# A change to a kernel

A Trainium2 kernel in raw Bass. Each change is traced through the code before it is run; then its result is given, and at the end why.

## The inputs

From the reference program:

~~~python
kernel_name = 'mk_conv_preact_d4_conv_nchw64_r2_b1ac08'
~~~

The reference program's inputs, by name, type and shape:

~~~text
x: float32 [32, 32, 56, 56]
L0_conv_W: float32 [56, 56]
L1_conv_spatial_weight: float32 [25]
L2_conv_w: float32 [1, 1, 3]
L3_conv_temperature: float32 [4, 1, 1]
L3_conv_w_qkv: float32 [160, 32]
L3_conv_w_dw3: float32 [160, 1, 3, 3]
L3_conv_w_dw5: float32 [160, 1, 5, 5]
L3_conv_w_dw7: float32 [160, 1, 7, 7]
L3_conv_w_fuse: float32 [160, 480]
L3_conv_b_fuse: float32 [160]
L3_conv_w_proj: float32 [32, 32]
~~~

## The kernel

This version passes the check below. Parts that the changes do not touch are left out, as marked.

~~~python
from contextlib import ExitStack
from itertools import chain
import numpy as np
import concourse.bass as bass
from concourse import mybir
B, C, H, W = 32, 32, 56, 56
N = H * W
P = 128
TB = P // C
T = B // TB
CS = C // 2
UB = P // CS
U = B // UB
# ... lines 14 to 26 left out
NP = 4
# ... lines 28 to 56 left out
def pair_views(buf, piece, unit):
    base, nb, sb, j0, ng, sg, w, d = piece
    u = unit
    if sg == 0:
        if sb == 0:
            lo = (base + j0) * u
            return buf[:, lo:lo + w * u], buf[:, lo + d * u:lo + (d + w) * u]
        r = buf[:, base * u:(base + nb * sb) * u].rearrange("p (b r) -> p b r", r=sb * u)
        return r[:, :, j0 * u:(j0 + w) * u], r[:, :, (j0 + d) * u:(j0 + d + w) * u]
    if sb == 0:
        r = buf[:, (base + j0) * u:(base + j0 + ng * sg) * u].rearrange(
            "p (g two k) -> p g two k", two=2, k=w * u)
        return r[:, :, 0, :], r[:, :, 1, :]
    r = buf[:, base * u:(base + nb * sb) * u].rearrange("p (b r) -> p b r", r=sb * u)
    r = r[:, :, j0 * u:(j0 + ng * sg) * u].rearrange("p b (g two k) -> p b g two k", two=2, k=w * u)
    return r[:, :, :, 0, :], r[:, :, :, 1, :]
def packed_view(buf, at, piece, unit):
    _, nb, sb, _, ng, sg, w, _ = piece
    r = buf[:, at * unit:(at + size(piece)) * unit]
    if sg == 0:
        return r if sb == 0 else r.rearrange("p (b k) -> p b k", b=nb)
    if sb == 0:
        return r.rearrange("p (g k) -> p g k", g=ng)
    return r.rearrange("p (b g k) -> p b g k", b=nb, g=ng)
def placed(stages):
    out, at = [], 0
    for pieces in stages:
        rows, here = [], 0
        for piece in pieces:
# ... lines 86 to 90 left out
def in_lots(stages):
    out = []
    for rows in stages:
        first, second = [], []
        for piece, at in rows:
            base, nb, sb, j0, ng, sg, w, d = piece
            if d == BIG or (sb == 0 and base == 0 and d == BIG // 2 and w == d and sg == BIG):
                for lo, hi, lot in ((0, 512, first), (512, 1024, second), (1024, w, first)):
                    if lo < hi:
                        lot.append(((base, nb, sb, j0 + lo, 1, 0, hi - lo, d), at + lo))
# ... lines 101 to 119 left out
    for (at, nb, sb, j0, ng, sg, w, d), _ in lot:
# ... lines 121 to 126 left out
BIG = 2048
ROW_NET, ROW_PAIRS = placed(network(N))
ROW_LOTS = in_lots([rows for _, rows, _ in ROW_NET])
LAST_LEVEL = next(q for q, (_, rows, _) in enumerate(ROW_NET) if rows[0][0][7] == BIG)
LOT_AT = [(0, max(sum(size(x) for x, _ in first) for first, _ in part))
          for part in (ROW_LOTS[:LAST_LEVEL], ROW_LOTS[LAST_LEVEL:])]
LOT_TMP = max(at + max(sum(size(x) for x, _ in second) for _, second in part)
              for (_, at), part in zip(LOT_AT, (ROW_LOTS[:LAST_LEVEL], ROW_LOTS[LAST_LEVEL:])))
for q, (first, second) in enumerate(ROW_LOTS):
    assert sum(size(x) for x, _ in first + second) == ROW_NET[q][2]
    assert not touched(first) & touched(second)
    if q and q != LAST_LEVEL:
        assert not touched(first) & touched(ROW_LOTS[q - 1][1])
IMG_NET, IMG_PAIRS = placed(network(H))
TMP = max(max(n for _, _, n in ROW_NET), W * max(n for _, _, n in IMG_NET))
# ... lines 142 to 144 left out
def program(nc, x, wdct_t, keep, ident_in, same_batch, same_head, shifts, sw, gate_w, temp,
# ... lines 146 to 149 left out
    with ctx:
        img = nc.dram_tensor("img", (2, B, N), f32).ap()
        ydct = nc.dram_tensor("ydct", (B, 2, N), f32).ap()
        x3d = nc.dram_tensor("x3d", (B * C, N), f32).ap()
# ... lines 154 to 163 stand in the diff
        x3_t = x3d.rearrange("(t p) n -> t p n", p=P)
        xpad_t = xpad.rearrange("(t p) n -> t p n", p=P)
# ... lines 166 to 168 left out
        def sb(name, shape, dt=f32):
            return ctx.enter_context(nc.sbuf_tensor(name, shape, dt))
# ... lines 171 to 189 left out
        def sem(name, scope=ctx):
            if name not in sems:
                sems[name] = scope.enter_context(nc.semaphore(name))
            return sems[name]
        round_done = sem("round_done")
        go = {n: sem("go_" + n) for n in ("pe", "act", "dve", "pool")}
        def end_round(eng, name):
            eng.drain().then_inc(round_done, 1)
            eng.wait_ge(go[name], 1)
            eng.sem_clear(go[name])
        def close_round(sp, used, names=("pe", "act", "dve", "pool")):
            sp.wait_ge(round_done, len(names))
            for s in used:
                sp.sem_clear(s)
            sp.sem_clear(round_done)
            for n in names:
                sp.sem_inc(go[n], 1)
# ... lines 207 to 212 left out
        s_const, s_rows, s_imgw, s_img, s_ydct = (sem(n, early) for n in (
            "s_const", "s_rows", "s_imgw", "s_img", "s_ydct"))
        s_chain, s_sq_in, s_sq_out = sem("s_chain", early), sem("s_sq_in", early), sem("s_sq_out", early)
        s_dct1, s_dct1c, s_dct2, s_dct2c = (sem(n, early) for n in ("s_dct1", "s_dct1c", "s_dct2", "s_dct2c"))
        s_taps, s_wmm, s_wcp = sem("s_taps", early), sem("s_wmm", early), sem("s_wcp", early)
        s_zero, s_norm = sem("s_zero", early), sem("s_norm", early)
# ... lines 219 to 272 left out
        def setup_vector(dve):
            done = [0]
            def link(ins):
                done[0] += 1
                ins.then_inc(s_chain, 1)
                dve.wait_ge(s_chain, done[0])
# ... lines 279 to 322 left out
            dve.wait_ge(s_chain, done[0])
# ... lines 324 to 369 left out
        a_x, a_y, a_st3, a_stp = sem("a_x", early), sem("a_y", early), sem("a_st3", early), sem("a_stp", early)
        a_ch, a_sqi, a_sqo, a_norm = sem("a_ch", early), sem("a_sqi", early), sem("a_sqo", early), sem("a_norm", early)
        a_sq, a_n2, a_n2e, a_nrm, a_nt = sem("a_sq", early), sem("a_n2", early), sem("a_n2e", early), sem("a_nrm", early), sem("a_nt", early)
        a_wide, a_rt, a_rni, a_sp = sem("a_wide", early), sem("a_rt", early), sem("a_rni", early), sem("a_sp", early)
        a_g0, a_q, a_pr, a_dot, a_s, a_g, a_acc, a_half = (sem(n, early) for n in (
            "a_g0", "a_q", "a_pr", "a_dot", "a_s", "a_g", "a_acc", "a_half"))
        a_yv, a_yc, a_e, a_x3, a_xp = sem("a_yv", early), sem("a_yc", early), sem("a_e", early), sem("a_x3", early), sem("a_xp", early)
# ... lines 377 to 403 left out
        a_init_done = sem("a_init")
# ... lines 405 to 425 left out
        class Chain:
            def __init__(self, dve):
                self.dve, self.done, self.norms = dve, 0, 0
            def link(self, ins):
                self.done += 1
                ins.then_inc(a_ch, 1)
                self.dve.wait_ge(a_ch, self.done)
# ... lines 433 to 444 left out
        def a_end_vector(chain, k):
# ... lines 446 to 465 left out
            chain.normalise(xpi, x).then_inc(a_xp, 1)
            yield
        def a_start_vector(chain, k):
# ... lines 469 to 477 left out
            chain.normalise(xi[k], x).then_inc(a_norm, 1)
# ... lines 479 to 647 left out
        def a_round_vector(dve, k, ends, starts):
            steps = Chain(dve)
            def beside():
# ... lines 651 to 665 left out
        b_in, b_out, b_mst = sem("b_in"), sem("b_out"), [sem(f"b_mst{i}") for i in range(4)]
        b_cp, b_mk, b_hi, b_xp = sem("b_cp"), sem("b_mk"), sem("b_hi"), sem("b_xp")
# ... lines 668 to 682 left out
        def b_sync(sp, u, beside, more):
            count = [0] * 4
            for d in range(2):
                for s, (at, _, n) in enumerate(IMG_NET):
                    q = d * SI + s
                    sp.wait_ge(b_mk, q + 1)
                    sp.dma_start(img_masks[2 * u + d, :, at * W:(at + n) * W], masks[:, q % 4, 0:n * W]).then_inc(b_mst[q % 4], 16)
                    count[q % 4] += 1
                    if q == 2:
                        sp.wait_ge(b_out, 16 * UB)
                    if q % 3 == 2:
                        next(beside, None)
                    if q == 5 and more is not None:
                        sp.wait_ge(b_cp, 1)
                        sp.sem_clear(b_in)
                        b_load(sp, more, bin_, b_in)
            sp.wait_ge(b_xp, 1)
            sp.sem_clear(b_out)
            for b in range(UB):
                sp.dma_start(xpad_u[u, b, 0:CS], bx[CS * b:CS * b + CS, :]).then_inc(b_out, 16)
            for _ in beside:
                pass
            for i in range(4):
                sp.wait_ge(b_mst[i], 16 * count[i])
            if more is None:
                sp.wait_ge(b_out, 16 * UB)
# ... lines 709 to 752 left out
        def b_vector(dve):
            for d in range(2):
                for s, (_, rows, _) in enumerate(IMG_NET):
# ... lines 756 to 762 left out
                    for piece, at in rows:
                        lo, hi = pair_views(src, piece, W)
                        last = nc.vector.tensor_tensor(packed_view(masks[:, q % 4, :], at, piece, W), lo, hi, ALU.is_gt)
                    last.then_inc(b_mk, 1)
                    for op, side in ((ALU.min, 0), (ALU.max, 1)):
                        for piece, at in rows:
                            lo, hi = pair_views(src, piece, W)
# ... lines 770 to 772 left out
        pay, vrow = [None, None], [None, None]
# ... lines 774 to 777 left out
        vtmp = take(st, TMP)
        WS_AT = st[0]
        SLOTS = 4
# ... lines 781 to 783 left out
        c_in, c_mm, c_ev = [sem("c_in0"), sem("c_in1")], sem("c_mm"), sem("c_ev")
        c_sems = [*c_in, c_mm, c_ev]
# ... lines 786 to 792 left out
        def c_sync(sp, t, chunks, pace):
            def load(i):
                at = CROWS * WP * chunks[i]
                for b in range(TB):
                    for j in range(4):
                        sp.dma_start(cx[i % 2][b][C * j:C * j + C].rearrange("p h w -> p (h w)"),
                                     xpad_tb[t, b, :, at + j:at + j + CSPAN]).then_inc(c_in[i % 2], 16)
            for i in range(2):
                load(i)
            for i in range(2, len(chunks)):
                for _ in range(NWD * pace):
                    yield
                sp.wait_ge(c_mm, NWD * (i - 1))
                load(i)
        def c_tensor(pe, chunks):
            n = 0
            for i in range(len(chunks)):
                pe.wait_ge(c_in[i % 2], 16 * 4 * TB * (i // 2 + 1))
                for w in range(NWD):
                    if n >= C_BANKS:
                        pe.wait_ge(c_ev, n + 1 - C_BANKS)
                    for g in range(NG):
                        y0, x0 = g // 2, 4 * (g % 2)
                        for b in range(TB):
                            last = nc.tensor.matmul(psum[C * b:C * b + C, n % C_BANKS, 0:CROWS * W],
                                                    wt[:, g, C * w:C * w + C],
                                                    cx[i % 2][b][:, y0:y0 + CROWS, x0:x0 + W], start=(g == 0),
                                                    stop=(g == NG - 1), tile_position=(0, C * b))
                    last.then_inc(c_mm, 1)
                    n += 1
        def c_scalar(act, b, chunks, pace, free=None):
            n = 0
            for _ in range(2 * pace):
                yield
            if free is not None:
                act.wait_ge(free, 16 * 2)
            for r in chunks:
                for w in range(NWD):
                    dst = vrow[b] if w == NP else word(b, w)
                    act.wait_ge(c_mm, n + 1)
                    nc.scalar.activation(dst[:, 448 * r:448 * r + 448], psum[:, n % C_BANKS, 0:448],
                                         ACT.Identity, bias=bias[:, w:w + 1]).then_inc(c_ev, 1)
                    n += 1
                    for _ in range(pace):
                        yield
        d_vcp, d_vlo, d_vhi, d_mk = sem("d_vcp"), sem("d_vlo"), sem("d_vhi"), sem("d_mk")
        d_cp, d_lo, d_hi = ([sem(f"d_{n}{k}") for k in range(2)] for n in ("cp", "lo", "hi"))
        d_mst = [sem(f"d_mst{i}") for i in range(4)]
        d_sems = [d_vcp, d_vlo, d_vhi, d_mk, *d_cp, *d_lo, *d_hi, *d_mst]
        pmask = psum[:, 4:8, :].rearrange("p k n -> p (k n)")
        d_mcp = sem("d_mcp")
        d_sems.append(d_mcp)
# ... lines 845 to 850 left out
        def bits(at, piece):
            return packed_view(pmask.bitcast(mybir.dt.uint32), at, piece, 1)
        def lot_rows(q, k):
            here = LOT_AT[q >= LAST_LEVEL][k]
            for piece, at in ROW_LOTS[q][k]:
                yield piece, at, here
                here += size(piece)
# ... lines 858 to 877 stand in the diff
                for piece, at in ROW_NET[q][1]:
                    last = nc.scalar.activation(packed_view(vtmp, at, piece, 1), pair_views(vrow[b], piece, 1)[0],
                                                ACT.Copy)
                last.then_inc(d_vcp, 1)
# ... lines 882 to 907 stand in the diff
                    dve.wait_ge(d_hi[0], q)
                    dve.wait_ge(d_hi[1], q)
                for piece, at in ROW_NET[q][1]:
                    last = nc.vector.tensor_tensor(packed_view(pmask, at, piece, 1),
                                                   packed_view(vtmp, at, piece, 1), pair_views(vrow[b], piece, 1)[1],
                                                   ALU.is_gt)
                last.then_inc(d_mk, 1)
            def lower_v(q):
                for piece, at in ROW_NET[q][1]:
                    lo, hi = pair_views(vrow[b], piece, 1)
                    last = nc.vector.tensor_tensor(lo, packed_view(vtmp, at, piece, 1), hi, ALU.min)
                last.then_inc(d_vlo, 1)
            def upper_v(q):
                dve.wait_ge(d_vlo, q + 1)
                for piece, at in ROW_NET[q][1]:
                    hi = pair_views(vrow[b], piece, 1)[1]
                    last = nc.vector.tensor_tensor(hi, packed_view(vtmp, at, piece, 1), hi, ALU.max)
                last.then_inc(d_vhi, 1)
            def lower(q, k):
# ... lines 927 to 929 left out
                for piece, at, _ in lot_rows(q, k):
                    lo, hi = pair_views(pay[b], piece, NP)
                    last = nc.vector.copy_predicated(lo, wide_mask(q, piece, at), hi)
                last.then_inc(d_lo[k], 1)
            def upper(q, k):
                dve.wait_ge(d_lo[k], q + 1)
                for piece, at, here in lot_rows(q, k):
                    hi = pair_views(pay[b], piece, NP)[1]
                    last = nc.vector.copy_predicated(hi, wide_mask(q, piece, at), packed_view(ptmp, here, piece, NP))
                last.then_inc(d_hi[k], 1)
            for s in range(SR):
# ... lines 941 to 943 left out
                next(beside, None)
                lower(s, 0)
                next(beside, None)
                upper(s, 0)
                next(beside, None)
# ... lines 949 to 976 stand in the diff
                    act.wait_ge(d_hi[0], q)
                for piece, at in ROW_NET[q][1]:
                    last = nc.scalar.activation(packed_view(stmp, at, piece, 1), pair_views(spos, piece, 1)[0],
                                                ACT.Copy)
                last.then_inc(d_cp[0], 1)
            act.wait_ge(s_pos, 1)
            keep(0)
            for s in range(SR):
                mask_copy(act, s)
                if s + 1 < SR:
                    keep(s + 1)
                for _ in range(SLOTS):
# ... lines 989 to 995 stand in the diff
                dve.wait_ge(d_vcp, q + 1)
                if q:
# ... lines 998 to 1013 stand in the diff
                dve.wait_ge(d_mcp, q + 1)
                for piece, at in rows:
                    lo, hi = pair_views(spos, piece, 1)
                    last = nc.vector.copy_predicated(lo, bits(at, piece), hi)
                last.then_inc(d_lo[0], 1)
                dve.wait_ge(d_lo[0], q + 1)
                for piece, at in rows:
                    hi = pair_views(spos, piece, 1)[1]
                    last = nc.vector.copy_predicated(hi, bits(at, piece),
                                                     packed_view(stmp, at, piece, 1))
# ... lines 1024 to 1047 stand in the diff
                if c >= 2:
# ... lines 1049 to 1055 stand in the diff
            leave(N // GC - 1)
# ... lines 1057 to 1064 stand in the diff
        E_NAMES = ("ssq", "rt", "rn", "sc", "tr", "trc", "a", "am", "ex", "p", "o", "oc", "st", "ch")
        es = {n: sem("e_" + n) for n in E_NAMES}
# ... lines 1067 to 1073 stand in the diff
        eqt = [take(st, NM * P).rearrange("p (k m) -> p k m", m=P) for _ in range(2)]
        eam = [take(st, NF * P) for _ in range(2)]
# ... lines 1076 to 1084 left out
        def pay_segment(b, a, i, f):
            if a == 0:
                return pay[b].rearrange("p (f n w) -> p f n w", f=NF, w=NP)[:, f, :, 2 * a + i]
            return pay[b].rearrange("p (n f w) -> p f n w", f=NF, w=NP)[:, f, :, 2 * a + i]
        def out1_segment(b, boxed, f):
            if boxed:
                return pay[b].rearrange("p (f n w) -> p f n w", f=NF, w=NP)[:, f, :, 0]
            return pay[b].rearrange("p (n f w) -> p f n w", f=NF, w=NP)[:, f, :, 0]
        class Pace:
            def __init__(self):
                self.at = 0
            def to(self, slot):
                while self.at < slot:
                    self.at += 1
                    yield
        def padded(steps, slots):
            at = 0
            for _ in steps:
                at += 1
                yield
# ... lines 1105 to 1114 stand in the diff
            act.wait_ge(h_ld, 16 * 2)
            return
            yield
        E_SLOTS = E_LAST + 4
        def e_sync(sp, t, e=es):
            pace = Pace()
            yield from pace.to(E_LAST)
            sp.wait_ge(e["oc"], 16)
            sp.dma_start(prod_t[t], eo).then_inc(e["st"], 16)
            sp.wait_ge(e["st"], 16)
        def e_scalar(act, b, e=es):
            pace = Pace()
# ... lines 1127 to 1149 left out
            for a in range(2):
                base = E_NEXT * a
                for n in range(2 * NF):
                    yield from pace.to(base + n)
# ... lines 1154 to 1160 left out
                yield from pace.to(base + E_ROOT)
                act.wait_ge(e["ssq"], 2 * NF * (a + 1))
                nc.scalar.activation(rt_c, ss_c, ACT.Sqrt).then_inc(e["rt"], 1)
                if a:
                    for n in range(8):
                        yield from pace.to(base + E_ROOT + n)
# ... lines 1167 to 1169 left out
                for n in range(2 * NF):
                    yield from pace.to(base + E_SCALE + n)
# ... lines 1172 to 1178 left out
                for g in range(len(K_GROUPS)):
                    yield from pace.to(base + E_TR + g)
                    keys(a, g)
                for f in range(2):
                    for g in range(2):
                        yield from pace.to(base + E_TR + len(K_GROUPS) + 2 * f + g)
# ... lines 1185 to 1199 left out
        def e_vector(dve, b, e=es):
            pace = Pace()
            done = [0]
            def link(ins):
                done[0] += 1
                ins.then_inc(e["ch"], 1)
                dve.wait_ge(e["ch"], done[0])
# ... lines 1207 to 1239 left out
        def e_tensor(pe, b, e=es):
# ... lines 1241 to 1297 left out
        f_st = [sem("f_st0"), sem("f_st1")]
        f_mld = [[sem(f"f_mld{w}{i}") for i in range(4)] for w in range(2)]
        f_cp = [sem("f_cp0"), sem("f_cp1")]
        f_lo = [sem("f_lo0"), sem("f_lo1")]
        f_hi = [sem("f_hi0"), sem("f_hi1")]
        f_x, f_add, f_turn = sem("f_x"), sem("f_add"), sem("f_turn")
# ... lines 1304 to 1320 left out
        def renew_masks(sp, w, stages, order):
            sp.wait_ge(f_hi[w], stages)
            for ld in f_mld[w]:
                sp.sem_clear(ld)
# ... lines 1325 to 1327 left out
        def back_scalar(act, net, unit, bufs, tmps, ready, q0=0):
            for i, (_, rows, _) in enumerate(reversed(net)):
                q = q0 + i
                for w in range(2):
# ... lines 1332 to 1335 left out
                    for piece, at in rows:
                        last = nc.scalar.activation(packed_view(tmps[w], at, piece, unit),
                                                    pair_views(bufs[w], piece, unit)[0], ACT.Copy)
                    last.then_inc(f_cp[w], 1)
        def back_vector(dve, net, unit, bufs, tmps, q0=0):
            for i, (_, rows, _) in enumerate(reversed(net)):
                q = q0 + i
                for w in range(2):
                    dve.wait_ge(f_cp[w], q + 1)
                    dve.wait_ge(f_mld[w][q % 4], 16 * (q // 4 + 1))
                    for piece, at in rows:
                        lo, hi = pair_views(bufs[w], piece, unit)
                        last = nc.vector.copy_predicated(lo, packed_view(fm[w][q % 4], at, piece, unit), hi)
                    last.then_inc(f_lo[w], 1)
                for w in range(2):
                    dve.wait_ge(f_lo[w], q + 1)
                    for piece, at in rows:
                        lo, hi = pair_views(bufs[w], piece, unit)
                        last = nc.vector.copy_predicated(hi, packed_view(fm[w][q % 4], at, piece, unit),
                                                         packed_view(tmps[w], at, piece, unit))
# ... lines 1356 to 1362 left out
        u_late = [pay[1][:, N * w:N * (w + 1)] for w in range(NP)]
        u_x3 = [*uws, vrow[1]]
        u_pr = [utmp[:, 0:N], utmp[:, N:2 * N]]
        u_ld, u_in = [sem(f"u_ld{w}") for w in range(NP)], sem("u_in")
        u_first_sems = [*u_ld, u_in]
        u_raw, u_mk = sem("u_raw"), sem("u_mk")
        u_cp, u_lo, u_hi = ([sem(f"u_{n}{k}") for k in range(2)] for n in ("cp", "lo", "hi"))
        u_mm, u_ev, u_add = sem("u_mm"), sem("u_ev"), sem("u_add")
        u_x, u_rst, u_ost = [sem(f"u_x{i}") for i in range(3)], [sem(f"u_rst{i}") for i in range(2)], sem("u_ost")
        u_sems = [*u_ld, u_in, u_raw, u_mk, *u_cp, *u_lo, *u_hi, u_mm, u_ev, u_add, *u_x, *u_rst, u_ost]
# ... lines 1373 to 1377 left out
        def u_first_sync(sp):
            pace = Pace()
            for w in range(NP):
                if w >= 2:
                    yield from pace.to(8 + 12 * w)
                    sp.wait_ge(u_in, w - 1)
                sp.dma_start(uws[w % 2], prod_t[U_TILES[0][w]]).then_inc(u_ld[w], 16)
        def u_first_scalar(act):
            pace = Pace()
            for w in range(NP):
# ... lines 1388 to 1403 stand in the diff
                        sp.dma_start(u_x3[w], x3_t[U_TILES[r][w]]).then_inc(u_x[w], 16)
                    if r == 0:
                        for w in range(NP):
                            sp.dma_start(u_late[w], prod_t[U_TILES[1][w]]).then_inc(u_ld[w], 16)
                    else:
                        g_load(sp, 0)
            for w in range(NP):
                sp.wait_ge(u_ev, 7 * (w + 1))
                for b in range(TB):
                    sp.dma_start(rd_t[U_TILES[r][w], b, 0:CS], u_pr[w % 2][C * b:C * b + CS, :]).then_inc(u_rst[w % 2], 16)
                sp.wait_ge(u_add, 7 * (w + 1))
                for b in range(TB):
                    sp.dma_start(out_t[U_TILES[r][w], b, CS:C], u_x3[w % 3][C * b + CS:C * b + C, :]).then_inc(u_ost, 16)
                if w == 0:
                    sp.wait_ge(u_ost, 16 * TB)
                    sp.dma_start(u_x3[0], x3_t[U_TILES[r][3]]).then_inc(u_x[0], 16)
            for i in range(2):
                sp.wait_ge(u_rst[i], 16 * 2 * TB)
            sp.wait_ge(u_ost, 16 * NP * TB)
# ... lines 1423 to 1429 stand in the diff
                    act.wait_ge(u_hi[0], i - 2)
                n = ROW_NET[SR - 1 - i][2]
                nc.scalar.activation(um[i % 3][:, 0:NP * n].rearrange("p (n w) -> p w n", w=NP), masks[:, :, 0:n],
                                     ACT.Copy).then_inc(u_mk, 1)
            def keep(i, k):
                q = SR - 1 - i
                if i:
                    act.wait_ge(u_hi[k], i)
                    if q == LAST_LEVEL - 1 or k == 0:
                        act.wait_ge(u_hi[1 - k], i)
                for piece, _, here in lot_rows(q, k):
                    last = nc.scalar.activation(packed_view(utmp, here, piece, NP), pair_views(uw, piece, NP)[0],
# ... lines 1442 to 1452 left out
            for i in range(SR):
                if i + 1 < SR:
                    keep(i + 1, 1)
                if i + 2 < SR:
# ... lines 1457 to 1463 stand in the diff
            for n in range(7 * NP):
                w, i = n // 7, n % 7
                act.wait_ge(u_mm, n + 1)
                if w >= 2 and i == 0:
                    act.wait_ge(u_rst[w % 2], 16 * TB)
# ... lines 1469 to 1475 stand in the diff
                    lo, hi = pair_views(uw, piece, NP)
                    mask = packed_view(um[i % 3], at, piece, NP)
                    if side:
                        last = nc.vector.copy_predicated(hi, mask, packed_view(utmp, here, piece, NP))
                    else:
                        last = nc.vector.copy_predicated(lo, mask, hi)
                return last
            for i in range(SR):
                dve.wait_ge(u_mk, i + 1)
                for k in (1, 0):
                    dve.wait_ge(u_cp[k], i + 1)
                    move(i, k, 0).then_inc(u_lo[k], 1)
# ... lines 1488 to 1493 stand in the diff
            for n in range(7 * NP):
                w, i = n // 7, n % 7
                if i == 0:
                    dve.wait_ge(u_x[w % 3], 16 * (w // 3 + 1))
                dve.wait_ge(u_ev, n + 1)
                c = slice(448 * i, 448 * i + 448)
                nc.vector.tensor_tensor(u_x3[w % 3][:, c], u_x3[w % 3][:, c], u_pr[w % 2][:, c],
                                        ALU.add).then_inc(u_add, 1)
# ... lines 1502 to 1510 left out
        g_ld = [sem("g_ld0"), sem("g_ld1")]
# ... lines 1512 to 1531 left out
        def g_sync(sp, r, more):
            for q, _ in enumerate(back_masks(sp, g_order(r))):
# ... lines 1534 to 1537 left out
                if q == 8 and more:
                    for w in range(2):
                        sp.wait_ge(f_turn, w + 1)
                        sp.sem_clear(g_ld[w])
# ... lines 1542 to 1548 left out
            for w in range(2):
                sp.wait_ge(f_st[w], 16 * UB)
                sp.sem_clear(f_st[w])
# ... lines 1552 to 1567 left out
        block = ctx.enter_context(nc.Block())
        GR = U // 2
# ... lines 1570 to 1576 stand in the diff
            close_round(sp, setup_sems)
            close_round(sp, [a_init_done])
            a_sync(sp, None, 0, 0)
            close_round(sp, a_sems)
            a_sync(sp, None, 1, 1)
            close_round(sp, a_sems)
            with sp.Fori(0, (T - 2) // 2) as i:
                for k in range(2):
                    a_sync(sp, i * 2 + k, i * 2 + k + 2, k)
                    close_round(sp, a_sems)
            for t in (T - 2, T - 1):
                a_sync(sp, t, None, t % 2)
# ... lines 1589 to 1612 stand in the diff
            with sp.Fori(0, GR - 1) as r:
                g_sync(sp, r, True)
                close_round(sp, f_sems)
            g_sync(sp, GR - 1, False)
            close_round(sp, f_sems + g_ld)
        @block.gpsimd
        def _(pool):
# ... lines 1620 to 1623 left out
            with pool.Fori(0, (T - 2) // 2):
# ... lines 1625 to 1627 left out
            end_round(pool, "pool")
            with pool.Fori(0, U):
# ... lines 1630 to 1639 stand in the diff
        @block.scalar
        def _(act):
# ... lines 1642 to 1647 left out
            with act.Fori(0, (T - 2) // 2):
                for k in (1, 0):
                    a_round_scalar(act, k, True, True)
            a_round_scalar(act, (T - 1) % 2, True, False)
            a_end_scalar(act)
            end_round(act, "act")
            b_scalar(act, iter(()))
            end_round(act, "act")
# ... lines 1656 to 1675 stand in the diff
            with act.Fori(0, GR):
                g_scalar(act)
                end_round(act, "act")
        @block.vector
        def _(dve):
# ... lines 1681 to 1688 left out
            with dve.Fori(0, (T - 2) // 2):
                for k in (1, 0):
                    a_round_vector(dve, k, True, True)
            a_round_vector(dve, (T - 1) % 2, True, False)
            for _ in a_end_vector(Chain(dve), (T - 1) % 2):
                pass
            end_round(dve, "dve")
# ... lines 1696 to 1714 stand in the diff
            with dve.Fori(0, GR):
                g_vector(dve)
                end_round(dve, "dve")
        @block.tensor
        def _(pe):
# ... lines 1720 to 1726 left out
            with pe.Fori(0, (T - 2) // 2):
# ... lines 1728 to 1731 left out
            end_round(pe, "pe")
            end_round(pe, "pe")
# ... lines 1734 to 1754 stand in the diff
            end_round(pe, "pe")
            with pe.Fori(0, GR):
                end_round(pe, "pe")
def kernel(**inputs):
    import concourse.bacc as _bacc
    from concourse.bass_utils import run_bass_kernel_spmd as _run
# ... lines 1761 to 1767 left out
    arrays = {
        "x": f["x"].reshape(B * C, N),
        "wdct_t": f["L0_conv_W"].T,
# ... lines 1771 to 1782 left out
        "fuse_t": f["L3_conv_w_fuse"].T,
        "bias_in": f["L3_conv_b_fuse"].reshape(O, 1),
        "proj_t": f["L3_conv_w_proj"].T,
# ... lines 1786 to 1788 left out
    for name, a in arrays.items():
        a = np.ascontiguousarray(a)
        given[f"in_{name}"] = a
        args.append(nc.dram_tensor(f"in_{name}", a.shape, mybir.dt.from_np(a.dtype), kind="ExternalInput").ap())
    args.append(nc.dram_tensor("out_0", (B * C, N), mybir.dt.float32, kind="ExternalOutput").ap())
# ... lines 1794 to 1796 left out
~~~

## The check

Each version is built for the chip and then run in the instruction-level simulator with its race detector on. The run must end, and the outputs must be finite and agree with the reference within bounds. A version can fail by a data race, a semaphore race, a deadlock, NaN or inf, wrong values, a read of memory that it has not written, or a refusal by the build. The simulator fills memory that was never written with NaN and refuses most reads of bytes that still belong to an earlier tile. The race detector takes semaphore waits and drains, with what follows from them, as order. Queue order serves between TensorE's matmuls and transposes, except in the row-tile case below; on another engine it does not order a compute instruction's write after an earlier compute instruction's read, whatever the distance. It also counts as data races, when nothing orders them, two engines on one PSUM bank and 32-partition quadrant, reads included; two matmuls from different row tiles of one tiling mode into one bank and quadrant; and two Pool instructions in which different Q7 cores both read or both write the same 16 partitions, the cores being counted from each operand's start partition. A wait on an engine's compute instruction covers its earlier compute instructions. Most reads of SBUF or PSUM bytes last written under another tensor's name are refused, padding included.

## Change 1, to the kernel above

~~~diff
--- before.py
+++ after.py
@@ -154,10 +154,11 @@
         xpad = nc.dram_tensor("xpad", (B * C, XPN), f32).ap()
         prodd = nc.dram_tensor("prodd", (B * C, N), f32).ap()
         rd = nc.dram_tensor("rd", (B * C, N), f32).ap()
-        payd = nc.dram_tensor("payd", (P * N, NP), f32).ap()
-        posd = nc.dram_tensor("posd", (P, N), mybir.dt.uint32).ap()
-        vsd = nc.dram_tensor("vsd", (P, N), f32).ap()
-        payq = nc.dram_tensor("payq", (P, N * NP), f32).ap()
+        NX = 2
+        payd = [nc.dram_tensor(f"payd{x}", (P * N, NP), f32).ap() for x in range(NX)]
+        posd = [nc.dram_tensor(f"posd{x}", (P, N), mybir.dt.uint32).ap() for x in range(NX)]
+        vsd = [nc.dram_tensor(f"vsd{x}", (P, N), f32).ap() for x in range(NX)]
+        payq = [nc.dram_tensor(f"payq{x}", (P, N * NP), f32).ap() for x in range(NX)]
         row_masks = nc.dram_tensor("row_masks", (T, P, ROW_PAIRS), u8).ap()
         img_masks = nc.dram_tensor("img_masks", (U * 2, P, IMG_PAIRS * W), u8).ap()
         x_t = x.rearrange("(t p) n -> t p n", p=P)
@@ -858,20 +859,20 @@
         def wide_mask(q, piece, at):
             n = size(piece)
             return pmask.bitcast(mybir.dt.uint32)[:, at:at + n].unsqueeze(2).to_broadcast([P, n, NP])
-        def d_sync(sp, t, beside):
+        def d_sync(sp, t, beside, slots=SLOTS):
             count = [0] * 4
             for q, (at, _, n) in enumerate(ROW_NET):
                 sp.wait_ge(d_mcp, q + 1)
                 sp.dma_start(row_masks[t, :, at:at + n], masks[:, q % 4, 0:n]).then_inc(d_mst[q % 4], 16)
                 count[q % 4] += 1
                 if q:
-                    for _ in range(SLOTS):
+                    for _ in range(slots):
                         next(beside, None)
             for _ in beside:
                 pass
             for i in range(4):
                 sp.wait_ge(d_mst[i], 16 * count[i])
-        def d_scalar(act, b, beside):
+        def d_scalar(act, b, beside, slots=SLOTS):
             def keep_v(q):
                 if q:
                     act.wait_ge(d_vhi, q)
@@ -882,26 +883,25 @@
             def keep_pay(q, k):
                 if q:
                     act.wait_ge(d_hi[k], q)
-                if q == LAST_LEVEL and k == 0:
-                    act.wait_ge(d_hi[1], q)
+                if q == LAST_LEVEL:
+                    act.wait_ge(d_hi[1 - k], q)
                 for piece, _, here in lot_rows(q, k):
                     last = nc.scalar.activation(packed_view(ptmp, here, piece, NP), pair_views(pay[b], piece, NP)[0],
                                                 ACT.Copy)
                 last.then_inc(d_cp[k], 1)
             keep_v(0)
             keep_pay(0, 0)
-            keep_pay(0, 1)
             for s in range(SR):
                 mask_copy(act, s)
+                keep_pay(s, 1)
                 if s + 1 < SR:
                     keep_v(s + 1)
                     keep_pay(s + 1, 0)
-                    keep_pay(s + 1, 1)
-                for _ in range(SLOTS):
+                for _ in range(slots):
                     next(beside, None)
             for _ in beside:
                 pass
-        def d_vector(dve, b, beside):
+        def d_vector(dve, b, beside, slots=SLOTS):
             def compare(q):
                 dve.wait_ge(d_vcp, q + 1)
                 if q:
@@ -949,28 +949,35 @@
                 lower(s, 1)
                 next(beside, None)
                 upper(s, 1)
+                for _ in range(4, slots):
+                    next(beside, None)
             for _ in beside:
                 pass
         s_pos, s_pay = sem("s_pos"), sem("s_pay")
-        p_st, p_ix, p_gat, p_out, p_done = (sem("p_st"), [sem(f"p_ix{k}") for k in range(2)], [sem(f"p_gat{k}") for k in range(2)],
+        p_st, p_ix, p_gat, p_out, p_done = ([sem(f"p_st{x}") for x in range(NX)], [sem(f"p_ix{k}") for k in range(2)], [sem(f"p_gat{k}") for k in range(2)],
                                             [sem(f"p_out{k}") for k in range(2)], sem("p_done"))
         GC = 49
         spos = ptmp[:, 0:N]
         stmp = ptmp[:, N:N + TMP]
-        upos = pay[0][:, 0:N].bitcast(mybir.dt.uint32)
+        upos = [pay[x][:, 0:N].bitcast(mybir.dt.uint32) for x in range(NX)]
         st = [WS_AT + 8448]
         gix = [take(st, GC).bitcast(mybir.dt.uint32) for _ in range(2)]
         gout = [take(st, GC * NP) for _ in range(2)]
-        def s_sync(sp, t, beside):
-            sp.dma_start(payd.rearrange("(p n) w -> p (n w)", p=P), pay[0]).then_inc(s_pay, 16)
+        def p_store(sp, x):
+            sp.dma_start(posd[x], upos[x]).then_inc(p_st[x], 16)
+            sp.dma_start(vsd[x], vrow[x]).then_inc(p_st[x], 16)
+        def s_sync(sp, t, x, beside):
+            if x:
+                p_store(sp, x - 1)
+            sp.dma_start(payd[x].rearrange("(p n) w -> p (n w)", p=P), pay[x]).then_inc(s_pay, 16)
             d_sync(sp, t, beside)
             sp.wait_ge(s_pay, 16)
-        def s_scalar(act, beside):
+        def s_scalar(act, x, beside):
             def keep(q):
                 if q:
                     act.wait_ge(d_vhi, q)
                 for piece, at in ROW_NET[q][1]:
-                    last = nc.scalar.activation(packed_view(vtmp, at, piece, 1), pair_views(vrow[0], piece, 1)[0],
+                    last = nc.scalar.activation(packed_view(vtmp, at, piece, 1), pair_views(vrow[x], piece, 1)[0],
                                                 ACT.Copy)
                 last.then_inc(d_vcp, 1)
                 if q:
@@ -989,7 +996,7 @@
                     next(beside, None)
             for _ in beside:
                 pass
-        def s_vector(dve):
+        def s_vector(dve, x):
             dve.wait_ge(s_pos, 1)
             for q in range(SR):
                 rows = ROW_NET[q][1]
@@ -998,16 +1005,16 @@
                     dve.wait_ge(d_hi[0], q)
                 for piece, at in rows:
                     last = nc.vector.tensor_tensor(packed_view(pmask, at, piece, 1),
-                                                   packed_view(vtmp, at, piece, 1), pair_views(vrow[0], piece, 1)[1],
+                                                   packed_view(vtmp, at, piece, 1), pair_views(vrow[x], piece, 1)[1],
                                                    ALU.is_gt)
                 last.then_inc(d_mk, 1)
                 for piece, at in rows:
-                    lo, hi = pair_views(vrow[0], piece, 1)
+                    lo, hi = pair_views(vrow[x], piece, 1)
                     last = nc.vector.tensor_tensor(lo, packed_view(vtmp, at, piece, 1), hi, ALU.min)
                 last.then_inc(d_vlo, 1)
                 dve.wait_ge(d_vlo, q + 1)
                 for piece, at in rows:
-                    hi = pair_views(vrow[0], piece, 1)[1]
+                    hi = pair_views(vrow[x], piece, 1)[1]
                     last = nc.vector.tensor_tensor(hi, packed_view(vtmp, at, piece, 1), hi, ALU.max)
                 last.then_inc(d_vhi, 1)
                 dve.wait_ge(d_cp[0], q + 1)
@@ -1024,24 +1031,22 @@
                 last.then_inc(d_hi[0], 1)
             dve.wait_ge(s_pay, 16)
             dve.wait_ge(d_hi[0], SR)
-            nc.vector.tensor_copy(upos, spos)
+            nc.vector.tensor_copy(upos[x], spos)
         def s_pool(pool):
             nc.gpsimd.iota(spos, pattern=[[1, N]], base=0, channel_multiplier=N,
                            allow_small_or_imprecise_dtypes=True).then_inc(s_pos, 1)
-        def p_pool(pool):
-            pool.dma_start(posd, upos).then_inc(p_st, 16)
-            pool.dma_start(vsd, vrow[0]).then_inc(p_st, 16)
-            pool.wait_ge(p_st, 16 * 2)
+        def p_pool(pool, x):
+            pool.wait_ge(p_st[x], 16 * 2)
             for k in range(2):
-                pool.dma_start(gix[k], posd[:, GC * k:GC * k + GC]).then_inc(p_ix[k], 16)
+                pool.dma_start(gix[k], posd[x][:, GC * k:GC * k + GC]).then_inc(p_ix[k], 16)
             def leave(c):
                 k = c % 2
                 pool.wait_ge(p_gat[k], 16 * GC * (c // 2 + 1))
                 at = GC * NP * c
-                pool.dma_start(payq[:, at:at + GC * NP], gout[k]).then_inc(p_out[k], 16)
+                pool.dma_start(payq[x][:, at:at + GC * NP], gout[k]).then_inc(p_out[k], 16)
                 if c + 2 < N // GC:
                     at = GC * (c + 2)
-                    pool.dma_start(gix[k], posd[:, at:at + GC]).then_inc(p_ix[k], 16)
+                    pool.dma_start(gix[k], posd[x][:, at:at + GC]).then_inc(p_ix[k], 16)
             for c in range(N // GC):
                 k = c % 2
                 pool.wait_ge(p_ix[k], 16 * (c // 2 + 1))
@@ -1049,7 +1054,7 @@
                     pool.wait_ge(p_out[k], 16 * (c // 2))
                 for j in range(GC):
                     nc.gpsimd.indirect_dma_start(
-                        gout[k][:, NP * j:NP * j + NP], None, payd,
+                        gout[k][:, NP * j:NP * j + NP], None, payd[x],
                         bass.IndirectOffsetOnAxis(ap=gix[k][:, j:j + 1], axis=0)).then_inc(p_gat[k], 16)
                 if c:
                     leave(c - 1)
@@ -1057,8 +1062,8 @@
             for k in range(2):
                 pool.wait_ge(p_out[k], 16 * (N // GC // 2))
             pool.dma_reset()
-            for x in (*p_ix, *p_gat, *p_out):
-                pool.sem_clear(x)
+            for done in (*p_ix, *p_gat, *p_out):
+                pool.sem_clear(done)
             pool.sem_inc(p_done, 1)
         E_ROOT, E_RECIP, E_SCALE, E_TR, E_SEG, E_SEGS, E_OUT, E_NEXT = 8, 14, 16, 24, 8, 40, 76, 68
         E_LAST = E_NEXT + E_OUT + 12
@@ -1067,7 +1072,7 @@
         e_sems = list(es.values())
         hs = {n: sem("h_" + n) for n in E_NAMES}
         h_ld = sem("h_ld")
-        h_sems = [*hs.values(), h_ld, p_st, p_done]
+        h_sems = [*hs.values(), h_ld]
         st = [WS_AT]
         ekt = take(st, NF * NM * P).rearrange("p (k m) -> p k m", m=P)
         eo = ekt.rearrange("p k m -> p (k m)")[:, 0:N]
@@ -1105,10 +1110,10 @@
             assert at <= slots
             for _ in range(slots - at):
                 yield
-        def h_load_sync(sp):
-            sp.wait_ge(p_done, 1)
-            sp.dma_start(pay[0], payq).then_inc(h_ld, 16)
-            sp.dma_start(vrow[0], vsd).then_inc(h_ld, 16)
+        def h_load_sync(sp, x):
+            sp.wait_ge(p_done, x + 1)
+            sp.dma_start(pay[x], payq[x]).then_inc(h_ld, 16)
+            sp.dma_start(vrow[x], vsd[x]).then_inc(h_ld, 16)
             return
             yield
         def h_load_scalar(act):
@@ -1388,16 +1393,16 @@
                 yield from pace.to(12 + 12 * w)
                 act.wait_ge(u_ld[w], 16)
                 nc.scalar.activation(tile_of(w), uws[w % 2], ACT.Copy).then_inc(u_in, 1)
-        def u_sync(sp, r, beside):
+        def u_sync(sp, r, beside, slots=SLOTS, late=60):
             for i in range(SR):
                 at, _, n = ROW_NET[SR - 1 - i]
                 if i:
                     sp.wait_ge(u_mk, i)
                 for w in range(NP):
                     sp.dma_start(masks[:, w, 0:n], row_masks[U_TILES[r][w], :, at:at + n]).then_inc(u_raw, 16)
-                for _ in range(SLOTS):
+                for _ in range(slots):
                     next(beside, None)
-                if i == 60:
+                if i == late:
                     for _ in beside:
                         pass
                     for w in range(3):
@@ -1423,7 +1428,7 @@
             if r == 0:
                 for w in range(NP):
                     sp.wait_ge(u_ld[w], 16)
-        def u_scalar(act, r, beside):
+        def u_scalar(act, r, beside, slots=SLOTS):
             def braid(i):
                 act.wait_ge(u_raw, 16 * NP * (i + 1))
                 if i >= 3:
@@ -1457,7 +1462,7 @@
                     braid(i + 2)
                 if i + 1 < SR:
                     keep(i + 1, 0)
-                for _ in range(SLOTS):
+                for _ in range(slots):
                     next(beside, None)
             for _ in beside:
                 pass
@@ -1469,7 +1474,7 @@
                     act.wait_ge(u_add, 7 * (w - 1))
                 nc.scalar.activation(u_pr[w % 2][:, 448 * i:448 * i + 448], psum[:, n % 8, 0:448],
                                      ACT.Copy).then_inc(u_ev, 1)
-        def u_vector(dve, beside):
+        def u_vector(dve, beside, slots=SLOTS):
             def move(i, k, side):
                 q = SR - 1 - i
                 for piece, at, here in lot_rows(q, k):
@@ -1488,6 +1493,8 @@
                     next(beside, None)
                     dve.wait_ge(u_lo[k], i + 1)
                     move(i, k, 1).then_inc(u_hi[k], 1)
+                    next(beside, None)
+                for _ in range(4, slots):
                     next(beside, None)
             for _ in beside:
                 pass
@@ -1570,7 +1577,7 @@
         CHUNKS = range(CCH)
         U_ORDER = [U - 1, *range(U - 1)]
         C_FIRST = [(), (0, 1, 2), (3, 4), (5, 6)]
-        LONG = ("pe", "act", "dve")
+        LONG, ALL = ("pe", "act", "dve"), ("pe", "act", "dve", "pool")
         @block.sync
         def _(sp):
             setup_sync(sp)
@@ -1589,24 +1596,25 @@
                 close_round(sp, a_sems)
             b_begin(sp)
             for n, u in enumerate(U_ORDER):
-                b_sync(sp, u, c_sync(sp, T - 1, C_FIRST[n], 1) if n else iter(()), U_ORDER[n + 1] if n + 1 < U else None)
+                b_sync(sp, u, c_sync(sp, T - 2, C_FIRST[n], 1) if n else iter(()), U_ORDER[n + 1] if n + 1 < U else None)
                 close_round(sp, b_sems + (c_sems if n else []))
-            s_sync(sp, T - 1, c_sync(sp, 0, CHUNKS, SLOTS))
-            close_round(sp, d_sems + c_sems + [s_pos, s_pay])
+            for x in range(NX):
+                s_sync(sp, T - 2 + x, x, c_sync(sp, (T - 1, 0)[x], CHUNKS, SLOTS))
+                close_round(sp, d_sems + c_sems + [s_pos, s_pay], LONG if x else ALL)
+            p_store(sp, NX - 1)
             d_sync(sp, 0, c_sync(sp, 1, CHUNKS, SLOTS))
             close_round(sp, d_sems + c_sems, LONG)
             with sp.Fori(0, (T - 4) // 2) as i:
                 for k in range(2):
                     d_sync(sp, i * 2 + k + 1, chain(e_sync(sp, i * 2 + k), c_sync(sp, i * 2 + k + 2, CHUNKS, SLOTS)))
                     close_round(sp, d_sems + e_sems + c_sems, LONG)
-            d_sync(sp, T - 3, chain(e_sync(sp, T - 4), c_sync(sp, T - 2, CHUNKS, SLOTS)))
-            close_round(sp, d_sems + e_sems + c_sems, LONG)
-            d_sync(sp, T - 2, chain(padded(e_sync(sp, T - 3), E_SLOTS), padded(h_load_sync(sp), 8),
-                                    padded(e_sync(sp, T - 1, hs), E_SLOTS), u_first_sync(sp)))
+            d_sync(sp, T - 3, chain(padded(e_sync(sp, T - 4), E_SLOTS), padded(h_load_sync(sp, 0), 8),
+                                    padded(e_sync(sp, T - 2, hs), E_SLOTS), u_first_sync(sp)), 5)
             close_round(sp, d_sems + e_sems + h_sems + u_first_sems, LONG)
+            u_sync(sp, 0, chain(padded(e_sync(sp, T - 3), E_SLOTS), padded(h_load_sync(sp, 1), 8),
+                                e_sync(sp, T - 1, hs)), 5, 68)
+            close_round(sp, e_sems + h_sems + u_sems + [*p_st, p_done], LONG)
             sp.sem_inc(go["pool"], 1)
-            u_sync(sp, 0, e_sync(sp, T - 2))
-            close_round(sp, e_sems + u_sems)
             u_sync(sp, 1, iter(()))
             close_round(sp, u_sems)
             g_begin(sp)
@@ -1630,10 +1638,11 @@
                 end_round(pool, "pool")
             s_pool(pool)
             end_round(pool, "pool")
-            p_pool(pool)
+            s_pool(pool)
+            for x in range(NX):
+                p_pool(pool, x)
             pool.wait_ge(go["pool"], 1)
             pool.sem_clear(go["pool"])
-            end_round(pool, "pool")
             end_round(pool, "pool")
             with pool.Fori(0, GR):
                 end_round(pool, "pool")
@@ -1656,20 +1665,20 @@
             for u in range(1, U):
                 b_scalar(act, c_scalar(act, 0, C_FIRST[u], 1))
                 end_round(act, "act")
-            s_scalar(act, c_scalar(act, 1, CHUNKS, SLOTS))
+            s_scalar(act, 0, c_scalar(act, 1, CHUNKS, SLOTS))
             end_round(act, "act")
-            d_scalar(act, 1, c_scalar(act, 0, CHUNKS, SLOTS, p_st))
+            s_scalar(act, 1, c_scalar(act, 0, CHUNKS, SLOTS, p_st[0]))
+            end_round(act, "act")
+            d_scalar(act, 0, c_scalar(act, 1, CHUNKS, SLOTS, p_st[1]))
             end_round(act, "act")
             with act.Fori(0, (T - 4) // 2):
-                for k in (0, 1):
-                    d_scalar(act, k, chain(e_scalar(act, 1 - k), c_scalar(act, 1 - k, CHUNKS, SLOTS)))
+                for k in range(2):
+                    d_scalar(act, 1 - k, chain(e_scalar(act, k), c_scalar(act, k, CHUNKS, SLOTS)))
                     end_round(act, "act")
-            d_scalar(act, 0, chain(e_scalar(act, 1), c_scalar(act, 1, CHUNKS, SLOTS)))
+            d_scalar(act, 1, chain(padded(e_scalar(act, 0), E_SLOTS + 8), h_load_scalar(act),
+                                   padded(e_scalar(act, 0, hs), E_SLOTS), u_first_scalar(act)), 5)
             end_round(act, "act")
-            d_scalar(act, 1, chain(padded(e_scalar(act, 0), E_SLOTS + 8), h_load_scalar(act),
-                                   padded(e_scalar(act, 0, hs), E_SLOTS), u_first_scalar(act)))
-            end_round(act, "act")
-            u_scalar(act, 0, e_scalar(act, 1))
+            u_scalar(act, 0, chain(padded(e_scalar(act, 1), E_SLOTS + 8), h_load_scalar(act), e_scalar(act, 1, hs)), 5)
             end_round(act, "act")
             u_scalar(act, 1, iter(()))
             end_round(act, "act")
@@ -1696,19 +1705,18 @@
             with dve.Fori(0, U):
                 b_vector(dve)
                 end_round(dve, "dve")
-            s_vector(dve)
-            end_round(dve, "dve")
-            d_vector(dve, 1, iter(()))
+            for x in range(NX):
+                s_vector(dve, x)
+                end_round(dve, "dve")
+            d_vector(dve, 0, iter(()))
             end_round(dve, "dve")
             with dve.Fori(0, (T - 4) // 2):
-                for k in (0, 1):
-                    d_vector(dve, k, e_vector(dve, 1 - k))
+                for k in range(2):
+                    d_vector(dve, 1 - k, e_vector(dve, k))
                     end_round(dve, "dve")
-            d_vector(dve, 0, e_vector(dve, 1))
+            d_vector(dve, 1, chain(padded(e_vector(dve, 0), E_SLOTS + 8), e_vector(dve, 0, hs)), 5)
             end_round(dve, "dve")
-            d_vector(dve, 1, chain(padded(e_vector(dve, 0), E_SLOTS + 8), e_vector(dve, 0, hs)))
-            end_round(dve, "dve")
-            u_vector(dve, e_vector(dve, 1))
+            u_vector(dve, chain(padded(e_vector(dve, 1), E_SLOTS + 8), e_vector(dve, 1, hs)), 5)
             end_round(dve, "dve")
             u_vector(dve, iter(()))
             end_round(dve, "dve")
@@ -1734,21 +1742,19 @@
             for u in range(1, U):
                 c_tensor(pe, C_FIRST[u])
                 end_round(pe, "pe")
-            for _ in range(2):
+            for _ in range(3):
                 c_tensor(pe, CHUNKS)
                 end_round(pe, "pe")
             with pe.Fori(0, (T - 4) // 2):
-                for k in (0, 1):
-                    e_tensor(pe, 1 - k)
+                for k in range(2):
+                    e_tensor(pe, k)
                     c_tensor(pe, CHUNKS)
                     end_round(pe, "pe")
-            e_tensor(pe, 1)
-            c_tensor(pe, CHUNKS)
-            end_round(pe, "pe")
-            e_tensor(pe, 0)
-            e_tensor(pe, 0, hs)
-            end_round(pe, "pe")
-            e_tensor(pe, 1)
+            for b in range(2):
+                e_tensor(pe, b)
+                e_tensor(pe, b, hs)
+                if b == 0:
+                    end_round(pe, "pe")
             u_tensor(pe)
             end_round(pe, "pe")
             u_tensor(pe)
~~~

### Trace

1. Hunks in order.
   - `payd`, `posd`, `vsd`, `payq` become lists of two.
   - `d_sync`, `d_scalar`, `d_vector` take `slots`. `keep_pay(s,1)` moves behind `mask_copy(s)`, and the LAST_LEVEL wait becomes symmetric.
   - `p_st` becomes two semaphores, and the stores move to SP in `p_store`.
   - `s_sync`, `s_scalar`, `s_vector` and `p_pool` take `x`. `p_done` counts to 2.
   - `h_load_sync` takes `x`.
   - `u_sync`, `u_scalar` and `u_vector` take `slots`, and `u_sync` also `late`.
   - The round lists on SP, Pool, Activation, Vector and Tensor change.

2. Round counts. B=32 and TB=4 give T=8. SP closes s0, s1, d(0), four loop rounds, d(5), u0, u1. Activation has s, s, d, four, d, u, u. Vector has s twice, d, four, d, u, u. Tensor has three `c_tensor` rounds, four, one after b=0, one after b=1 with `u_tensor`, and a last one. These agree. Pool ends a round for s0, then runs `s_pool`, two `p_pool`, waits for `go["pool"]`, and ends one round for u1. SP closes s1 through u0 with `LONG` and then does `sem_inc(go["pool"], 1)`. The counts match.

3. Buffers. Tile 6 is built in buffer 0 and sorted in s0 while tile 7 goes to buffer 1. In s1 tile 7 is sorted and tile 0 goes to buffer 0. Then d(0) uses 0, and loop k=0 has d(1) in 1 with e(0) and c(2) in 0. The last loop trip leaves tile 5 in buffer 1 and tile 4 in 0. d(5) uses 1 with e(4) in 0, then `pay[0]` receives `payq[0]` (tile 6). u0 has e(5) in 1, then `payq[1]` (tile 7). Parity holds. `U_TILES` is not printed. `u_first_sync` now needs tiles among 0..4 and 6, which cannot be settled here.

4. Does anything overwrite `upos[0]` before its store? Vector's `tensor_copy(upos[x], spos)` is drained before round s0 closes, then `p_store(sp, 0)` reads it. `c_scalar(..., p_st[0])` waits for 32 before its first write to buffer 0. For x=1 the same holds with `p_st[1]`. The full 32 covers both DMAs, which is what the Trainium skill's DMA page asks for.

5. Pool's DRAM reads. `payd[0]` is complete by SP's `wait_ge(s_pay, 16)` before Pool's go. `payd[1]` is complete by the same wait before SP issues `p_store(sp, 1)`, whose completion Pool awaits. `s_pos` in s1 is cleared with `LONG`, but Activation and Vector both waited for it, so the iota increment precedes the clear. `p_ix`, `p_gat`, `p_out` are fully waited on before Pool clears them. `p_done` and `p_st` are cleared after SP saw `p_done` reach 2. No race is left there.

6. `keep_pay(s,1)` after `mask_copy(s)`: it waits for `d_hi[1]` ≥ s, and `keep_pay(s,0)` on the same queue had already waited for `d_hi[0]` ≥ s. Vector's lot 0 writes of stage s are disjoint from lot 1 by the assert. `compare(s)` needs `d_vcp` and `d_hi` of s only, so `mask_copy(s)` does not depend on the moved copy. At LAST_LEVEL both lots wait for both counts.

7. Can the side work in u0 block the main work? SP's `u_sync` loads masks of stage i and then takes `slots` steps of `beside`. `e_sync` does `pace.to(E_LAST)` and `wait_ge(e["oc"], 16)`. E_LAST = 68+76+12 = 156. So the step with index 156 blocks SP. With slots=5 this is in i = 156//5 = 31, with masks 0..31 loaded.

8. Activation in stage i issues `braid(i + 2)` ahead of its steps, and `braid(j)` waits for `u_raw` 16·NP·(j+1), that is for load j. With load 31 the last one issued, `braid(31)` in stage 29 passes. Stage 29's steps are taken, 150 in all, indices 0..149. Stage 30 then stops at `braid(32)`, which waits for `u_raw` 16·4·33. Load 32 is behind SP's `oc` wait.

9. Which index increments `oc` last? The copying lines are left out. The printed frame in `e_scalar` has `if a: for n in range(8): yield from pace.to(base + E_ROOT + n)`. With base 68 that is 76..83, exactly E_OUT + n of the first half. This fits the first half's eight output copies on Activation; which engine makes the second half's, for sixteen `oc` in all, is not printed. The second half's copies would then be at 68+76+n = 144..151.

10. The old numbers for this reading. With slots=4, step 156 falls in i=39, masks 0..39 are loaded, `braid(39)` is in Activation's stage 37, and its steps reach index 151. That is just 151, and the old version ran. With slots=5 only 149 is reached, and copies 150 and 151, if they are Activation's, are not issued. In that case `oc` stays at 14.

11. Could Vector or Tensor free the cycle? Vector reaches stage 31, lot 1, and stops at `u_cp[0]` from `keep(31, 0)`, itself behind `braid(32)`. Tensor supplies only products. `late=68` comes after i=31, so draining `beside` there does not help. `padded` passes each step through and moves nothing earlier. The second chain has the same form: SP would block at 168+156 = 324, i=64, with Activation's steps up to 314 against copies up to 319, if these are Activation's.

12. The d(5) round with slots=5 is looser. SP's stores trail the mask copies by four `masks` slots, so `e_sync` at q about 32 leaves Activation several stages to go on.

13. Forecast: data placement, stores, clears and round counts close. The fault expected is a cycle in u0: SP waits for `e["oc"]` 16, Activation waits in `braid(32)` for a mask load that SP has not issued. It holds on every schedule if Activation issues the last copies, at 150 and 151, an engine and a placement inferred from the frame, not printed. The unseen `U_TILES` is a smaller risk and would be met later.

Verdict before the run: it deadlocks (chance of passing: 27 in 100).

### Result

The version deadlocked.

~~~text
DeadlockException: Deadlock detected!
simulate(): machine quiescent with 10 timeline(s) still parked — deadlock:
  Core 0: ACT waits for SP, SP waits for ACT.
  The program has branches, so an instruction said to be still to come may never run.
  Core 0: ACT is stuck at I-31619 (Activation, kernel.py:1395): u_ld2 (Sem243) is 0 and must be >= 16. SP I-4054 (DMACopy, kernel.py:1389) would add 16, but comes 1 instruction after I-4052, where SP is stuck; 1 more instruction would add to it.
  Core 0: SP is stuck at I-4052 (DMACopy, kernel.py:866): d_mcp (Sem181) is 73 and must be >= 74. ACT I-31622 (Activation, kernel.py:851) would add 1, but comes 2 instructions after I-31619, where ACT is stuck; 4 more instructions would add to it.
  Core 0: PE is stuck at I-62396 (ISA, kernel.py:200): go_pe (Sem101) is 0 and must be >= 1. SP I-4119 (ISA, kernel.py:205) would add 1, but comes 58 instructions after I-4052, where SP is stuck; 4 more instructions would add to it.
  Core 0: DVE is stuck at I-44340 (CopyPredicated, kernel.py:932): d_mcp (Sem181) is 73 and must be >= 74. ACT I-31622 (Activation, kernel.py:851) would add 1, but comes 2 instructions after I-31619, where ACT is stuck; 4 more instructi
~~~

## Trying a fix

Activation stands at `act.wait_ge(u_ld[w], 16)` with w=2, while SP needs `d_mcp` 74, that is `mask_copy(73)`. Both `u_first` generators start at step 160+8+160 = 328. Activation's w=2 copy is step 364, the last of stage 72 at five slots. SP's load is step 360, but `d_sync` takes no steps at q=0, so it falls in q=73. Four slots put both in stage 91. Passing `slots` 5 to this round broke that; step 12 of the trace looked only at `e_sync`. A repair must bring the load into q=72 or earlier; moving SP leaves Activation's schedule alone. Steps 7 to 11 describe a like slip in u0 if the last copies are Activation's, which is not printed: `e_sync` blocking no earlier than i=32 and i=65 would then free it. The message's last line is cut.

~~~diff
--- before.py
+++ after.py
@@ -1385,5 +1385,5 @@
             for w in range(NP):
                 if w >= 2:
-                    yield from pace.to(8 + 12 * w)
+                    yield from pace.to(4 + 12 * w)
                     sp.wait_ge(u_in, w - 1)
                 sp.dma_start(uws[w % 2], prod_t[U_TILES[0][w]]).then_inc(u_ld[w], 16)
@@ -1612,5 +1612,5 @@
                                     padded(e_sync(sp, T - 2, hs), E_SLOTS), u_first_sync(sp)), 5)
             close_round(sp, d_sems + e_sems + h_sems + u_first_sems, LONG)
-            u_sync(sp, 0, chain(padded(e_sync(sp, T - 3), E_SLOTS), padded(h_load_sync(sp, 1), 8),
+            u_sync(sp, 0, chain(padded(iter(()), 8), padded(e_sync(sp, T - 3), E_SLOTS), padded(h_load_sync(sp, 1), 8),
                                 e_sync(sp, T - 1, hs)), 5, 68)
             close_round(sp, e_sems + h_sems + u_sems + [*p_st, p_done], LONG)
~~~

The w=2 load moves to step 356, in q=72, whose mask copy precedes Activation's wait; w=3 lands in q=74 before Activation's stage 75. Both `u_in` waits are for earlier copies. In u0 the `oc` waits move to steps 164 and 332, i=32 and i=66, before `late` 68, so loads 32 and 65 are issued before them. The left-out `U_TILES` and the unseen vector steps remain the main risks. Chance of passing: 73 in 100.

The patched version passed the check.

The run confirms that the message's cycle is gone; the patched version was not run on a chip. The `u_first_sync` line cures it by position and gives up nothing of the change. The hunk of eight empty steps in u0 rests on left-out lines, was not tested alone and is not proven.

"Four slots put both in stage 91" is false: there are 78 stages. "A repair must" is too strong: a later Activation wait, in stage 73, would also serve.

## Why change 1 failed

Two in-order queues with crossed semaphore waits stop when each waits ahead of the increment that the other needs. That comes from the code and the message.

The message's four further `d_mcp` increments give 78 stages. With four slots these end at call 311 on Activation, before call 328, so `u_first` ran only in the closing `for _ in beside` and was safe.

A chip would hang too, since the Trainium skill's "Debugging Trainium Hangs" names unsatisfiable waits as a cause.

The trace in hindsight. The outcome was right by a wrong cause: step 13 put the cycle in u0, at `braid(32)`, while the message shows it one round earlier, between `d_mcp` and `u_ld2`.

Step 12 decided the miss. "leaves Activation several stages to go on" was tested only near q=32. At q=73 Activation is in stage 72, with no stage to spare.

Step 9's "144..151" was inferred over left-out lines, and the cycle of steps 10, 11 and 13 rests on it. No printed run bears it out: the failing version stopped before u0, and the patched version delays SP's side steps there. The call arithmetic of steps 7 and 8 recounts correctly. The pass also settles the doubt over `U_TILES` in step 3 for the simulator.

To carry over. When the number of side steps per stage changes, recompute for every semaphore wait in the side chains, on a load or on a copy, the stage in which one queue waits and the stage in which the other issues the increment. Then check that no wait of the main work closes a cycle between the two. Include the chains that formerly ran only in the drain after the loop.
